# A change to a kernel

A Trainium2 kernel in raw Bass. Each change is traced through the code before it is run; then its result is given, and at the end why.

## The inputs

The reference program's inputs, by name, type and shape:

~~~text
x: float32 [8, 128, 128]
ctx_1024: float32 [8, 128, 128]
g_xattn: float32 [1]
g_ffn: float32 [1]
L0_xattn_wq_w: float32 [128, 128]
L0_xattn_wq_b: float32 [128]
L0_xattn_wk_w: float32 [128, 128]
L0_xattn_wk_b: float32 [128]
L0_xattn_wv_w: float32 [128, 128]
L0_xattn_wv_b: float32 [128]
L0_xattn_wc_w: float32 [128, 128]
L0_xattn_wc_b: float32 [128]
L0_ffn_Wr: float32 [128, 8]
L0_ffn_W1: float32 [8, 128, 512]
L0_ffn_b1: float32 [8, 512]
L0_ffn_W2: float32 [8, 512, 128]
L0_ffn_b2: float32 [8, 128]
~~~

## The kernel

This version passes the check below. Parts that the changes do not touch are left out, as marked.

~~~python
from contextlib import ExitStack
import concourse.bass as bass
from concourse import mybir
ALU = mybir.AluOpType
ACT = mybir.ActivationFunctionType
F32 = mybir.dt.float32
BF16 = mybir.dt.bfloat16
I32 = mybir.dt.int32
U32 = mybir.dt.uint32
AX_X = mybir.AxisListType.X
P = 128
HEADS = 16
EPS = 1e-5
NO_TOKEN = 65535
def gated_block_kernel(nc, x, ctx, kq_params, vcr_params, expert_biases, w1, w2, out):
    B, S, D = x.shape
    E, _, F = w1.shape
    T = B * S
    NT = T // P
    NH = 2
    TH = NT // NH
    W = TH * P
    FC = F // P
    BLOCKS = (T + E * (P - 1)) // P
    RING = 3
    G = BLOCKS // RING
    PACKS = [(0, 1), (1, RING)] + [(RING * g, RING * (g + 1)) for g in range(1, G)]
    WARM = 4
    AHEAD = 2 * RING
    MU, RS, GATE, ID, ROW = D, D + 1, D + 2, D + 3, D + 4
    NB = F + D
    BP, BROWS = 32, 72
    assert S == P and D == P and W == 512 and F == 512 and BLOCKS == G * RING and E == 8
    x_rows = x.rearrange("b p d -> p b d")
    ctx_rows = ctx.rearrange("b p d -> p b d")
    out_rows = out.rearrange("b p d -> (b p) d")
    NONE = E * T
    SLOTS = NONE + P
    COPIES = 5
    assert SLOTS % (P * COPIES) == 0
    slots = nc.dram_tensor("slots", (SLOTS, ROW), F32).ap()
    with ExitStack() as stack:
        def sb(name, shape, dt=F32):
            return stack.enter_context(nc.sbuf_tensor(name, shape, dt))
        def sem(name):
            return stack.enter_context(nc.semaphore(name))
        x_sb = sb("x_sb", [P, NT, D])
        c_sb = sb("c_sb", [P, NT, D])
        kq_sb = sb("kq_sb", [P, 2 * D + 4])
        wk_sb, wq_sb = kq_sb[:, 0:D], kq_sb[:, D:2 * D]
        bk_sb, bq_sb, g_sb = kq_sb[:, 2 * D:2 * D + 1], kq_sb[:, 2 * D + 1:2 * D + 2], kq_sb[:, 2 * D + 2:2 * D + 4]
        vcr_sb = sb("vcr_sb", [P, 3 * D + E + 1])
        wv_sb, wc_sb, wr_sb = vcr_sb[:, 0:D], vcr_sb[:, D:2 * D], vcr_sb[:, 2 * D:2 * D + E]
        bv_sb, bc_sb = vcr_sb[:, 2 * D + E:2 * D + E + 1], vcr_sb[:, 2 * D + E + 1:3 * D + E + 1]
        be_sb = sb("be_sb", [BROWS, NB])
        w2_sb = sb("w2_sb", [P, E, FC, D])
        diff = sb("diff", [P, P])
        ident = sb("ident", [P, P])
# ... lines 59 to 63 left out
        before = sb("before", [P, P], BF16)
        ones = sb("ones", [P, P], BF16)
        rev = sb("rev", [P, E])
        ediff = sb("ediff", [P, E, E])
        not_later = sb("not_later", [P, E, E])
        first_slot = sb("first_slot", [P, BLOCKS])
        row_no = sb("row_no", [BROWS, 1], I32)
        row_low = sb("row_low", [BROWS, 1], I32)
        row_e = sb("row_e", [BROWS, 1])
        expert_slot = sb("expert_slot", [1, TH, E], BF16)
        no_rows = sb("no_rows", [P, SLOTS // P // COPIES * ROW], U32)
        stats = sb("stats", [P, NT, 6])
# ... lines 76 to 82 left out
        rows = sb("rows", [P, NT, ROW])
# ... lines 84 to 98 left out
        stop_of = sb("stop_of", [P, E])
        passed = sb("passed", [P, BLOCKS, E])
        eb_f = sb("eb_f", [P, BLOCKS])
        b_select = sb("b_select", [BROWS, BLOCKS], BF16)
        eb = sb("eb", [1, BLOCKS], I32)
        placed = sb("placed", [P, NT, E])
        pos_f = sb("pos_f", [P, NT])
# ... lines 106 to 108 left out
        start_f = sb("start_f", [1, BLOCKS])
        start = sb("start", [1, BLOCKS], I32)
        pos = sb("pos", [P, NT], I32)
        b_parts = sb("b_parts", [BROWS, NB], BF16)
        b_mid = sb("b_mid", [BROWS, NB], BF16)
        b_rest = sb("b_rest", [BROWS, NB])
        slot_rows = sb("slot_rows", [P, BLOCKS, ROW])
        sx = sb("sx", [P, BLOCKS, D])
        sxT = sb("sxT", [P, BLOCKS, P])
        w1_sb = sb("w1_sb", [P, RING, F])
        hid = sb("hid", [P, RING, FC, P])
        gelu_warm = sb("gelu_warm", [P, 1])
        res = sb("res", [P, BLOCKS, D])
        ps = [stack.enter_context(nc.psum_tensor(f"ps{i}", [P, 512], F32)) for i in range(8)]
        x_in = [sem(f"x_in{h}") for h in range(NH)]
        c_in = [sem(f"c_in{h}") for h in range(NH)]
        kq_in, vcr_in, be_in, w2_in = sem("kq_in"), sem("vcr_in"), sem("be_in"), sem("w2_in")
        slots_cleared, slots_written = sem("slots_cleared"), sem("slots_written")
        rows_in = [sem(f"rows_in{p}") for p in range(len(PACKS))]
        w1_in = [sem(f"w1_in{u}") for u in range(RING)]
        stored = sem("stored")
        diff_made, ident_made, masks_made, ones_made, norow_made, ids_made, iotas_made = (
            sem(n) for n in ("diff_made", "ident_made", "masks_made", "ones_made", "norow_made", "ids_made", "iotas_made"))
        half_made, eps_done, eps2_done = sem("half_made"), sem("eps_done"), sem("eps2_done")
        inv_done, row_made, bsel_done, gbc_done = sem("inv_done"), sem("row_made"), sem("bsel_done"), sem("gbc_done")
        share1_done, qk1_done = sem("share1_done"), sem("qk1_done")
        depth_made, earlier_made = sem("depth_made"), sem("earlier_made")
        (st_done, mv_done, rstd_done, xn_done, cT_ps, cT_done, xnT_ps, xnT_done, k_ps, q_ps, v_ps, sum_ps,
# ... lines 137 to 144 left out
                             "logit_done", "top_done", "below_done", "expo_done", "total_done", "pmax_done",
                             "gate_done", "hit_done", "score_done", "best_done", "onehot_done", "count_ps",
                             "route_step", "eb_done", "place_done", "pos_done"))
        bpart_done, brest_done, rank_ps, start_done, eslot_made, sx_done, sxT_ps, sxT_done, h_ps, hid_done, e_ps, res_done = (
            sem(n) for n in ("bpart_done", "brest_done", "rank_ps", "start_done", "eslot_made", "sx_done", "sxT_ps", "sxT_done", "h_ps", "hid_done", "e_ps", "res_done"))
        def pack_of(b):
            return next(p for p, (a, z) in enumerate(PACKS) if a <= b < z)
        block = stack.enter_context(nc.Block())
        @block.sync
        def _(sp):
            for h in range(NH):
                t = slice(h * TH, (h + 1) * TH)
                sp.dma_start(c_sb[:, t, :], ctx_rows[:, t, :]).then_inc(c_in[h], 16)
                sp.dma_start(x_sb[:, t, :], x_rows[:, t, :]).then_inc(x_in[h], 16)
            sp.dma_start(be_sb[:], expert_biases).then_inc(be_in, 16)
            sp.wait_ge(norow_made, 1)
            sp.dma_start(slots.rearrange("(p c b) r -> p c (b r)", p=P, c=COPIES),
                         no_rows[:].bitcast(F32).unsqueeze(1).broadcast_to([P, COPIES, SLOTS // P // COPIES * ROW]))\
              .then_inc(slots_cleared, 16)
            sp.dma_start(w2_sb[:], w2.rearrange("e (c p) d -> p e c d", p=P)).then_inc(w2_in, 16)
            def load_w1(b, u, used):
                e = sp.value_load(eb[0:1, bass.ds(b, 1)], min_val=0, max_val=E - 1)
                if used is not None:
                    sp.wait_ge(h_ps, used)
                sp.dma_start(w1_sb[:, u, :], w1[bass.ds(e, 1), :, :].rearrange("o d f -> d (o f)")).then_inc(w1_in[u], 16)
            sp.wait_ge(eb_done, 1)
            for u in range(RING):
                load_w1(u, u, None)
            sp.wait_ge(start_done, 1)
            firsts = [sp.value_load(start[0:1, b:b + 1], min_val=0, max_val=NONE) for b in range(AHEAD)]
            sp.wait_ge(slots_written, 16 * NT)
            for b in range(AHEAD):
                sp.dma_start(slot_rows[:, b, :], slots[bass.ds(firsts[b], P), :]).then_inc(rows_in[pack_of(b)], 16)
            with sp.Fori(1, G) as i:
                for u in range(RING):
                    load_w1(RING * i + u, u, RING * i + u - (RING - 1))
        @block.gpsimd
        def _(pool):
            pool.iota(diff[:], [[1, P]], base=P, channel_multiplier=-1,
                      allow_small_or_imprecise_dtypes=True).then_inc(diff_made, 1)
            pool.memset(minus_half[:], -0.5).then_inc(half_made, 1)
            pool.memset(no_rows[:], NO_TOKEN).then_inc(norow_made, 1)
            pool.memset(ones[:], 1.0).then_inc(ones_made, 1)
            pool.iota(rows[:, :, ID].bitcast(I32), [[P, NT]], base=0, channel_multiplier=1).then_inc(ids_made, 1)
            def rstd(h, var, var_done, eps_done, done):
                pool.wait_ge(var_done, (h + 1) * TH)
                pool.tensor_scalar(var, var, EPS, None, ALU.add).then_inc(eps_done, 1)
                pool.wait_ge(eps_done, h + 1)
                pool.tensor_tensor(var, var, minus_half[:], ALU.pow).then_inc(done, 1)
# ... lines 194 to 196 left out
            pool.iota(rev[:], [[-1, E]], base=E, channel_multiplier=0,
                      allow_small_or_imprecise_dtypes=True).then_inc(iotas_made, 1)
            pool.iota(ediff[:], [[1, E], [-1, E]], base=0, channel_multiplier=0,
                      allow_small_or_imprecise_dtypes=True).then_inc(iotas_made, 1)
            pool.iota(first_slot[:], [[P, BLOCKS]], base=0, channel_multiplier=0,
                      allow_small_or_imprecise_dtypes=True).then_inc(iotas_made, 1)
            pool.iota(expert_slot[:], [[0, TH], [T, E]], base=0, channel_multiplier=0,
                      allow_small_or_imprecise_dtypes=True).then_inc(eslot_made, 1)
            pool.iota(row_no[:], [[0, 1]], base=0, channel_multiplier=1).then_inc(iotas_made, 1)
            pool.wait_ge(vcr_in, 16)
            pool.wait_ge(tg_done, 1)
            pool.tensor_scalar(gated_bc[:], bc_sb, tg[:, 0:1], None, ALU.mult).then_inc(gbc_done, 1)
            pool.wait_ge(gbc_done, 1)
            for h in range(NH):
                ts = slice(h * TH, (h + 1) * TH)
                pool.tensor_tensor(xb[:, ts, :], x_sb[:, ts, :], gated_bc[:].unsqueeze(1).broadcast_to([P, TH, D]),
                                   ALU.add).then_inc(xb_done, 1)
            s = slice(0, W)
            pool.wait_ge(inv_done, 1)
            pool.tensor_tensor(share[:, s], kf[:, s], inv[:, s], ALU.mult).then_inc(share_done, 1)
            pool.wait_ge(share_done, 1)
            pool.wait_ge(qf_done, 1)
            pool.tensor_tensor(qk[:, s], qf[:, s], share[:, s], ALU.mult).then_inc(qk_done, 1)
            pool.wait_ge(be_in, 16)
            pool.wait_ge(bpart_done, 1)
            pool.tensor_tensor(b_rest[:], be_sb[:], b_parts[:], ALU.subtract).then_inc(brest_done, 1)
            pool.wait_ge(brest_done, 1)
            pool.wait_ge(bpart_done, 2)
            pool.tensor_tensor(b_parts[2 * BP:BROWS, :], b_rest[2 * BP:BROWS, :], b_mid[2 * BP:BROWS, :],
                               ALU.subtract).then_inc(brest_done, 1)
            pool.wait_ge(brest_done, 2)
            for h in range(NH):
                rstd(h, rows[:, h * TH:(h + 1) * TH, RS], mv2_done, eps2_done, rstd2_done)
            pool.wait_ge(slots_cleared, 16)
            pool.wait_ge(ids_made, 1)
            for t in range(NT):
# ... lines 233 to 235 left out
                pool.indirect_dma_start(
                    out=slots, out_offset=bass.IndirectOffsetOnAxis(ap=pos[:, t:t + 1].bitcast(U32), axis=0),
                    in_=rows[:, t, :], in_offset=None).then_inc(slots_written, 16)
            pool.wait_ge(start_done, 1)
            pool.wait_ge(slots_written, 16 * NT)
            for b in range(AHEAD, BLOCKS):
                first = pool.value_load(start[0:1, b:b + 1], min_val=0, max_val=NONE)
                pool.dma_start(slot_rows[:, b, :], slots[bass.ds(first, P), :]).then_inc(rows_in[pack_of(b)], 16)
            for b in range(BLOCKS):
                pool.wait_ge(res_done, b + 1)
                pool.indirect_dma_start(
                    out=out_rows,
                    out_offset=bass.IndirectOffsetOnAxis(ap=slot_rows[:, b, ID:ID + 1].bitcast(U32), axis=0),
                    in_=res[:, b, :], in_offset=None, bounds_check=T - 1, oob_is_err=False).then_inc(stored, 16)
            pool.wait_ge(stored, 16 * BLOCKS)
        @block.scalar
        def _(act):
            act.dma_start(kq_sb[:], kq_params).then_inc(kq_in, 16)
            act.dma_start(vcr_sb[:], vcr_params).then_inc(vcr_in, 16)
            def copy_ct(h):
                act.wait_ge(cT_ps, h + 1)
                act.activation(cT[:, h * W:(h + 1) * W], ps[4 * h][:], ACT.Copy).then_inc(cT_done, 1)
            def elu_parts(h, ready, bank, exp, relu, bias, done):
                s = slice(h * W, (h + 1) * W)
                act.wait_ge(ready, h + 1)
                act.activation(exp[:, s], bank[:], ACT.Exp, bias=bias).then_inc(done, 1)
                act.activation(relu[:, s], bank[:], ACT.Relu, bias=bias).then_inc(done, 1)
            def copy_xnt(h):
                act.wait_ge(xnT_ps, h + 1)
                act.activation(xnT[:, h * W:(h + 1) * W], ps[4 * h + 1][:], ACT.Copy).then_inc(xnT_done, 1)
            act.wait_ge(kq_in, 16)
            act.activation(tg[:], g_sb, ACT.Tanh).then_inc(tg_done, 1)
            copy_ct(0)
            copy_ct(1)
# ... lines 270 to 272 left out
            copy_xnt(1)
            elu_parts(0, q_ps, ps[3], qexp, qrelu, bq_sb, q_act)
            elu_parts(1, q_ps, ps[7], qexp, qrelu, bq_sb, q_act)
            act.wait_ge(be_in, 16)
            act.activation(b_parts[:], be_sb[:], ACT.Copy).then_inc(bpart_done, 1)
            act.wait_ge(brest_done, 1)
            act.activation(b_mid[:], b_rest[:], ACT.Copy).then_inc(bpart_done, 1)
            act.activation(b_parts[BP:2 * BP, :], b_rest[BP:2 * BP, :], ACT.Copy).then_inc(bpart_done, 1)
            def copy_xn2t(h):
                act.wait_ge(xn2T_ps, h + 1)
                act.activation(xn2T[:, h * W:(h + 1) * W], ps[4 * h + 3][:], ACT.Copy).then_inc(xn2T_done, 1)
            def exp_below(h):
                ts = slice(h * TH, (h + 1) * TH)
                act.wait_ge(below_done, h + 1)
                act.activation(expo[:, ts, :], below[:, ts, :], ACT.Exp).then_inc(expo_done, 1)
            copy_xn2t(0)
            copy_xn2t(1)
            exp_below(0)
            exp_below(1)
            act.wait_ge(expo_done, NH)
            act.activation(gelu_warm[:], expo[:, 0, 0:1], ACT.Gelu)
            def copy_sxt(p):
                a, z = PACKS[p]
                act.wait_ge(sxT_ps, p + 1)
                act.activation(sxT[:, a:z, :],
                               ps[6 + p % 2][:, 0:(z - a) * P].rearrange("p (b s) -> p b s", s=P),
                               ACT.Copy).then_inc(sxT_done, 1)
            def gelu(b, u, read):
                act.wait_ge(h_ps, b + 1)
                if read is not None:
                    act.wait_ge(e_ps, read)
                act.activation(hid[:, u, :, :], ps[u][:].rearrange("p (c s) -> p c s", c=FC),
                               ACT.Gelu).then_inc(hid_done, 1)
            copy_sxt(0)
            copy_sxt(1)
            for u in range(RING):
# ... lines 309 to 318 left out
        def _(dve):
            dve.wait_ge(diff_made, 1)
            dve.tensor_scalar(ident[:], diff[:], float(P), None, ALU.is_equal).then_inc(ident_made, 1)
            dve.tensor_copy(diff_i[:], diff[:]).then_inc(depth_made, 1)
            dve.tensor_scalar(before[:], diff[:], float(P), None, ALU.is_gt).then_inc(masks_made, 1)
            dve.wait_ge(depth_made, 1)
            dve.tensor_scalar(depth_diff[:], diff_i[:], D // HEADS - 1, None, ALU.bitwise_and).then_inc(depth_made, 1)
            dve.wait_ge(depth_made, 2)
            dve.tensor_scalar(same_depth[:], depth_diff[:], 0.0, None, ALU.is_equal).then_inc(depth_made, 1)
            dve.wait_ge(depth_made, 3)
            dve.scalar_tensor_tensor(head_sum[:], diff[:], float(P), same_depth[:], ALU.is_ge, ALU.mult).then_inc(masks_made, 1)
            def mean_var(h, src, stats, pair, st_done, mv_done):
                for t in range(h * TH, (h + 1) * TH):
                    dve.bn_stats(stats[:, t, :], src[:, t, 0:D]).then_inc(st_done, 1)
                for t in range(h * TH, (h + 1) * TH):
                    dve.wait_ge(st_done, t + 1)
                    dve.bn_aggr(pair[:, t, :], stats[:, t, :]).then_inc(mv_done, 1)
            def normalise(h, src, pair, dst, rstd_done, done):
                dve.wait_ge(rstd_done, h + 1)
                for t in range(h * TH, (h + 1) * TH):
                    last = dve.tensor_scalar(dst[:, t, :], src[:, t, 0:D], pair[:, t, 0:1], pair[:, t, 1:2],
                                             ALU.subtract, ALU.mult)
                last.then_inc(done, 1)
# ... lines 342 to 346 left out
            def elu_sum(dst, exp, relu, h, arrived, done):
                s = slice(h * W, (h + 1) * W)
                dve.wait_ge(arrived, 2 * h + 2)
                dve.scalar_tensor_tensor(dst[:, s], exp[:, s], 1.0, relu[:, s], ALU.min, ALU.add).then_inc(done, 1)
            elu_sum(kf, kexp, krelu, 0, k_act, kf_done)
            elu_sum(kf, kexp, krelu, 1, k_act, kf_done)
            for h in range(NH):
                dve.wait_ge(sum_ps, h + 1)
                dve.reciprocal(inv[:, h * W:(h + 1) * W], ps[4 * h][:]).then_inc(inv_done, 1)
                elu_sum(qf, qexp, qrelu, h, q_act, qf_done)
            dve.wait_ge(iotas_made, 4)
            dve.tensor_scalar(not_later[:], ediff[:], 0.0, None, ALU.is_ge).then_inc(earlier_made, 1)
            dve.tensor_scalar(row_low[:], row_no[:], E - 1, None, ALU.bitwise_and).then_inc(row_made, 1)
            dve.wait_ge(row_made, 1)
            dve.tensor_copy(row_e[:], row_low[:]).then_inc(row_made, 1)
            s = slice(W, T)
            dve.wait_ge(inv_done, 2)
            dve.tensor_tensor(share[:, s], kf[:, s], inv[:, s], ALU.mult).then_inc(share1_done, 1)
            dve.wait_ge(share1_done, 1)
            dve.wait_ge(qf_done, 2)
            dve.tensor_tensor(qk[:, s], qf[:, s], share[:, s], ALU.mult).then_inc(qk1_done, 1)
            for h, ready in enumerate((qk_done, qk1_done)):
                s = slice(h * W, (h + 1) * W)
                dve.wait_ge(v_ps, h + 1)
                dve.wait_ge(ready, 1)
                dve.scalar_tensor_tensor(attn[:, s], ps[4 * h + 1][:], bv_sb, qk[:, s], ALU.add, ALU.mult).then_inc(attn_done, 1)
            pair2 = rows[:, :, MU:MU + 2]
            for h in range(NH):
# ... lines 375 to 377 left out
                dve.scalar_tensor_tensor(rows[:, ts, 0:D], ps[4 * h + 2][:].rearrange("p (t d) -> p t d", d=D), tg[:, 0:1],
                                         xb[:, ts, :], ALU.mult, ALU.add).then_inc(x1_done, 1)
                dve.wait_ge(x1_done, h + 1)
                mean_var(h, rows, stats2, pair2, st2_done, mv2_done)
# ... lines 382 to 384 left out
            def choose(h):
# ... lines 386 to 390 left out
                dve.tensor_tensor(hit[:, ts, :], logit, top[:, ts].unsqueeze(2).broadcast_to(te),
                                  ALU.is_equal).then_inc(hit_done, 1)
                dve.tensor_tensor(below[:, ts, :], logit, top[:, ts].unsqueeze(2).broadcast_to(te),
                                  ALU.subtract).then_inc(below_done, 1)
                dve.wait_ge(hit_done, h + 1)
                dve.tensor_tensor(score[:, ts, :], hit[:, ts, :], rev[:].unsqueeze(1).broadcast_to(te),
# ... lines 397 to 402 left out
            def gates(h):
                ts = slice(h * TH, (h + 1) * TH)
                dve.wait_ge(expo_done, h + 1)
                dve.reduce_sum(total[:, ts], expo[:, ts, :], AX_X).then_inc(total_done, 1)
                dve.wait_ge(total_done, h + 1)
                dve.reciprocal(pmax[:, ts], total[:, ts]).then_inc(pmax_done, 1)
                dve.wait_ge(pmax_done, h + 1)
                dve.tensor_scalar(rows[:, ts, GATE], pmax[:, ts], tg[:, 1:2], None, ALU.mult).then_inc(gate_done, 1)
            def positions(h):
                ts = slice(h * TH, (h + 1) * TH)
                rank = ps[4 * h + 1][:, 0:TH * E].rearrange("p (t e) -> p t e", e=E)
                dve.wait_ge(rank_ps, h + 1)
                dve.tensor_tensor(placed[:, ts, :], rank, onehot[:, ts, :], ALU.mult).then_inc(place_done, 1)
                dve.wait_ge(place_done, 2 * h + 1)
                dve.reduce_sum(pos_f[:, ts], placed[:, ts, :], AX_X).then_inc(place_done, 1)
                dve.wait_ge(place_done, 2 * h + 2)
                dve.tensor_copy(pos[:, ts], pos_f[:, ts]).then_inc(pos_done, 1)
# ... lines 420 to 423 left out
            dve.wait_ge(count_ps, 1)
            dve.tensor_scalar(padded[:], ps[0][:, 0:E], float(P - 1), None, ALU.add).then_inc(route_step, 1)
            dve.wait_ge(route_step, 1)
            dve.tensor_scalar(room[:], padded[:], 7, 7, ALU.logical_shift_right, ALU.logical_shift_left).then_inc(route_step, 1)
            dve.wait_ge(route_step, 2)
            dve.wait_ge(earlier_made, 1)
            dve.tensor_tensor(eprod[:], not_later[:], room[:].unsqueeze(1).broadcast_to([P, E, E]), ALU.mult).then_inc(route_step, 1)
            dve.wait_ge(route_step, 3)
            dve.reduce_sum(stop_of[:], eprod[:], AX_X).then_inc(route_step, 1)
            be = [P, BLOCKS, E]
            dve.wait_ge(route_step, 4)
            dve.tensor_tensor(passed[:], stop_of[:].unsqueeze(1).broadcast_to(be),
                              first_slot[:].unsqueeze(2).broadcast_to(be), ALU.is_le).then_inc(route_step, 1)
            dve.wait_ge(route_step, 5)
            dve.reduce_sum(eb_f[:], passed[:], AX_X).then_inc(route_step, 1)
            dve.tensor_tensor(room_before[:], passed[0:1, :, :], room[0:1, :].unsqueeze(1).broadcast_to([1, BLOCKS, E]),
                              ALU.mult).then_inc(route_step, 1)
            dve.wait_ge(route_step, 6)
            dve.tensor_scalar(eb[:], eb_f[0:1, :], float(E - 1), None, ALU.min).then_inc(eb_done, 1)
            dve.wait_ge(route_step, 7)
            dve.reduce_sum(used_before[:], room_before[:], AX_X).then_inc(route_step, 1)
            dve.scalar_tensor_tensor(slot_sum[:], eb_f[0:1, :], float(T), first_slot[0:1, :], ALU.mult, ALU.add).then_inc(route_step, 1)
            dve.wait_ge(route_step, 9)
            dve.tensor_tensor(start_f[:], slot_sum[:], used_before[:], ALU.subtract).then_inc(route_step, 1)
            dve.wait_ge(route_step, 10)
            dve.tensor_scalar(start[:], start_f[:], float(NONE), None, ALU.min).then_inc(start_done, 1)
            dve.wait_ge(row_made, 2)
            dve.tensor_scalar(b_select[:], eb_f[0:BROWS, :], row_e[:], None, ALU.is_equal).then_inc(bsel_done, 1)
            def normalise_slots(p):
                a, z = PACKS[p]
                dve.wait_ge(rows_in[p], 16 * (z - a))
                for b in range(a, z):
                    last = dve.tensor_scalar(sx[:, b, :], slot_rows[:, b, 0:D], slot_rows[:, b, MU:MU + 1],
                                             slot_rows[:, b, RS:RS + 1], ALU.subtract, ALU.mult)
                last.then_inc(sx_done, 1)
            def residual(b, u):
                dve.wait_ge(e_ps, b + 1)
                dve.scalar_tensor_tensor(res[:, bass.ds(b, 1), :].rearrange("p o d -> p (o d)"), ps[3 + u][:, 0:D],
                                         slot_rows[:, bass.ds(b, 1), GATE],
                                         slot_rows[:, bass.ds(b, 1), 0:D].rearrange("p o d -> p (o d)"),
                                         ALU.mult, ALU.add).then_inc(res_done, 1)
            for p in range(len(PACKS) - 2):
                normalise_slots(p)
            for u in range(RING):
# ... lines 468 to 474 left out
        def _(pe):
            def turn(dst, src):
                return pe.transpose(dst, src, ident[:])
            pe.wait_ge(ident_made, 1)
            def turn_c(h):
                pe.wait_ge(c_in[h], 16)
                for t in range(TH):
                    mm = turn(ps[4 * h][:, t * P:(t + 1) * P], c_sb[:, h * TH + t, :])
                mm.then_inc(cT_ps, 1)
            def turn_xn(h):
                pe.wait_ge(xn_done, h + 1)
                for t in range(TH):
                    mm = turn(ps[4 * h + 1][:, t * P:(t + 1) * P], xn[:, h * TH + t, :])
                mm.then_inc(xnT_ps, 1)
            def keys(h):
                pe.wait_ge(cT_done, h + 1)
                pe.matmul(ps[4 * h + 2][:], wk_sb, cT[:, h * W:(h + 1) * W], start=True, stop=True).then_inc(k_ps, 1)
            def queries(h):
                pe.wait_ge(xnT_done, h + 1)
                pe.matmul(ps[4 * h + 3][:], wq_sb, xnT[:, h * W:(h + 1) * W], start=True, stop=True).then_inc(q_ps, 1)
            def sums(h):
                pe.wait_ge(kf_done, h + 1)
                pe.matmul(ps[4 * h][:], head_sum[:], kf[:, h * W:(h + 1) * W], start=True, stop=True).then_inc(sum_ps, 1)
            def values(h):
                pe.matmul(ps[4 * h + 1][:], wv_sb, cT[:, h * W:(h + 1) * W], start=True, stop=True).then_inc(v_ps, 1)
# ... lines 500 to 520 left out
            def turn_xn2(h):
                pe.wait_ge(xn2_done, h + 1)
                for t in range(TH):
                    mm = turn(ps[4 * h + 3][:, t * P:(t + 1) * P], xn2[:, h * TH + t, :])
                mm.then_inc(xn2T_ps, 1)
            def logits(h):
                pe.wait_ge(xn2T_done, h + 1)
                for t in range(TH):
                    mm = pe.matmul(ps[4 * h][:, t * E:(t + 1) * E], xn2T[:, (h * TH + t) * P:(h * TH + t + 1) * P],
                                   wr_sb, start=True, stop=True)
                mm.then_inc(logit_ps, 1)
            def ranks(h):
                R = ps[4 * h + 1]
                a, z = h * TH, (h + 1) * TH
                pe.wait_ge(onehot_done, h + 1)
                pe.matmul(R[:, 0:TH * E], ones[0:1, :], expert_slot[:].rearrange("o t e -> o (t e)"), start=True, stop=False)
                for t in range(z - 1):
                    to = max(t + 1 - a, 0)
                    pe.matmul(R[:, to * E:TH * E].rearrange("p (t e) -> p t e", e=E), ones[:],
                              onehot[:, t:t + 1, :].broadcast_to([P, TH - to, E]),
                              start=False, stop=False, skip_group_check=True)
                pe.matmul(R[:, 0:TH * E], before[:], onehot[:, a:z, :].rearrange("p t e -> p (t e)"),
                          start=False, stop=True).then_inc(rank_ps, 1)
            turn_xn2(0)
            turn_xn2(1)
            logits(0)
            logits(1)
            pe.wait_ge(ones_made, 1)
            pe.wait_ge(eslot_made, 1)
            ranks(0)
            ranks(1)
            for t in range(NT):
                mm = pe.matmul(ps[0][:, 0:E], ones[:], onehot[:, t, :], start=(t == 0), stop=(t == NT - 1))
            mm.then_inc(count_ps, 1)
            def turn_sx(p):
                a, z = PACKS[p]
                pe.wait_ge(sx_done, p + 1)
                if p >= 2:
                    pe.wait_ge(sxT_done, p - 1)
                for b in range(a, z):
                    mm = turn(ps[6 + p % 2][:, (b - a) * P:(b - a + 1) * P], sx[:, b, :])
                mm.then_inc(sxT_ps, 1)
            def hidden(b, u, nth):
                pe.wait_ge(w1_in[u], 16 * nth)
                for c in range(FC):
                    to = ps[u][:, c * P:(c + 1) * P]
                    pe.matmul(to, b_parts[:, c * P:(c + 1) * P], b_select[:, bass.ds(b, 1)].broadcast_to([BROWS, P]),
                              start=True, stop=False)
                    mm = pe.matmul(to, w1_sb[:, u, c * P:(c + 1) * P],
                                   sxT[:, bass.ds(b, 1), :].rearrange("p o s -> p (o s)"), start=False, stop=True)
                mm.then_inc(h_ps, 1)
            def expert(b):
                return pe.value_load(eb[0:1, bass.ds(b, 1)], min_val=0, max_val=E - 1)
            def result(b, u, e, read):
                to = ps[3 + u][:, 0:D]
                if read is not None:
                    pe.wait_ge(res_done, read)
                pe.matmul(to, b_select[:, bass.ds(b, 1)].broadcast_to([BROWS, P]), b_parts[:, F:NB],
                          start=True, stop=False)
                pe.wait_ge(hid_done, b + 1)
                for c in range(FC):
                    mm = pe.matmul(to, hid[:, u, c, :], w2_sb[:, bass.ds(e, 1), c, :].rearrange("p o d -> p (o d)"),
                                   start=False, stop=(c == FC - 1))
                mm.then_inc(e_ps, 1)
            pe.wait_ge(eb_done, 1)
            pe.wait_ge(bsel_done, 1)
            pe.wait_ge(bpart_done, 3)
            pe.wait_ge(brest_done, 2)
            pe.wait_ge(w2_in, 16)
            def keep_warm(arrived, count):
                pe.wait_ge(arrived, count)
                for _ in range(WARM):
                    pe.matmul(ps[3][:], ones[0:BROWS, :], b_parts[:, 0:512], start=True, stop=True)
            keep_warm(w1_in[0], 16)
            keep_warm(w1_in[1], 16)
            keep_warm(slots_written, 16 * NT)
            turn_sx(0)
            pe.wait_ge(sxT_done, 1)
            hidden(0, 0, 1)
            turn_sx(1)
            for b in range(2 * RING):
                e = expert(b)
                pe.wait_ge(sxT_done, pack_of(b + 1) + 1)
                hidden(b + 1, (b + 1) % RING, (b + 1) // RING + 1)
                result(b, b % RING, e, b - (RING - 1) if b >= RING else None)
                if b + 2 < len(PACKS):
                    turn_sx(b + 2)
            pe.wait_ge(sxT_done, len(PACKS))
            with pe.Fori(2, G - 1) as i:
                for u in range(RING):
# ... lines 611 to 619 left out
_OUTS = [((8, 128, 128), 'float32')]
def kernel(**inputs):
# ... lines 622 to 626 left out
    P = 128
    def rows(v):
        return _np.broadcast_to(v, (P, v.shape[-1]))
    def column(v):
        return v.reshape(P, 1)
    biases = _np.concatenate([a['L0_ffn_b1'], a['L0_ffn_b2']], axis=1)
    spaced = _np.zeros((72, biases.shape[1]), biases.dtype)
    for part in range(3):
        spaced[32 * part:32 * part + 8] = biases
    laid = {
        'x': a['x'],
        'ctx': a['ctx_1024'],
        'kq_params': _np.concatenate([a['L0_xattn_wk_w'], a['L0_xattn_wq_w'], column(a['L0_xattn_wk_b']),
                                      column(a['L0_xattn_wq_b']), rows(a['g_xattn']), rows(a['g_ffn'])], axis=1),
        'vcr_params': _np.concatenate([a['L0_xattn_wv_w'], a['L0_xattn_wc_w'], a['L0_ffn_Wr'],
                                       column(a['L0_xattn_wv_b']), rows(a['L0_xattn_wc_b'])], axis=1),
        'expert_biases': spaced,
        'w1': a['L0_ffn_W1'],
        'w2': a['L0_ffn_W2'],
    }
    nc = _bacc.Bacc("TRN2", target_bir_lowering=False, num_devices=1)
    arrays, args = {}, []
    for name, value in laid.items():
        value = _np.ascontiguousarray(value)
        arrays[f"in_{name}_dram"] = value
        args.append(nc.dram_tensor(f"in_{name}_dram", value.shape, _mybir.dt.from_np(value.dtype),
                                   kind="ExternalInput").ap())
    for i, (shape, dtype) in enumerate(_OUTS):
        dt = _mybir.dt.from_np(_np.dtype(dtype))
        args.append(nc.dram_tensor(f"out_{i}_dram", shape, dt, kind="ExternalOutput").ap())
# ... lines 657 to 660 left out
~~~

## The check

Each version is built for the chip and then run in the instruction-level simulator with its race detector on. The run must end, and the outputs must be finite and agree with the reference within bounds. A version can fail by a data race, a semaphore race, a deadlock, NaN or inf, wrong values, a read of memory that it has not written, or a refusal by the build. The simulator fills memory that was never written with NaN and refuses most reads of bytes that still belong to an earlier tile. The race detector takes semaphore waits and drains, with what follows from them, as order. Queue order serves between TensorE's matmuls and transposes, except in the row-tile case below; on another engine it does not order a compute instruction's write after an earlier compute instruction's read, whatever the distance. It also counts as data races, when nothing orders them, two engines on one PSUM bank and 32-partition quadrant, reads included; two matmuls from different row tiles of one tiling mode into one bank and quadrant; and two Pool instructions in which different Q7 cores both read or both write the same 16 partitions, the cores being counted from each operand's start partition. A wait on an engine's compute instruction covers its earlier compute instructions. Most reads of SBUF or PSUM bytes last written under another tensor's name are refused, padding included.

## Change 1, to the kernel above

~~~diff
--- before.py
+++ after.py
@@ -12,7 +12,7 @@
 HEADS = 16
 EPS = 1e-5
 NO_TOKEN = 65535
-def gated_block_kernel(nc, x, ctx, kq_params, vcr_params, expert_biases, w1, w2, out):
+def gated_block_kernel(nc, x, ctx, kq_params, vcr_params, w1, w2, b2, out):
     B, S, D = x.shape
     E, _, F = w1.shape
     T = B * S
@@ -28,8 +28,6 @@
     WARM = 4
     AHEAD = 2 * RING
     MU, RS, GATE, ID, ROW = D, D + 1, D + 2, D + 3, D + 4
-    NB = F + D
-    BP, BROWS = 32, 72
     assert S == P and D == P and W == 512 and F == 512 and BLOCKS == G * RING and E == 8
     x_rows = x.rearrange("b p d -> p b d")
     ctx_rows = ctx.rearrange("b p d -> p b d")
@@ -49,10 +47,11 @@
         kq_sb = sb("kq_sb", [P, 2 * D + 4])
         wk_sb, wq_sb = kq_sb[:, 0:D], kq_sb[:, D:2 * D]
         bk_sb, bq_sb, g_sb = kq_sb[:, 2 * D:2 * D + 1], kq_sb[:, 2 * D + 1:2 * D + 2], kq_sb[:, 2 * D + 2:2 * D + 4]
-        vcr_sb = sb("vcr_sb", [P, 3 * D + E + 1])
+        vcr_sb = sb("vcr_sb", [P, 3 * D + E + 1 + E * FC])
         wv_sb, wc_sb, wr_sb = vcr_sb[:, 0:D], vcr_sb[:, D:2 * D], vcr_sb[:, 2 * D:2 * D + E]
         bv_sb, bc_sb = vcr_sb[:, 2 * D + E:2 * D + E + 1], vcr_sb[:, 2 * D + E + 1:3 * D + E + 1]
-        be_sb = sb("be_sb", [BROWS, NB])
+        b1_sb = vcr_sb[:, 3 * D + E + 1:].rearrange("p (e c) -> p e c", c=FC)
+        b2_sb = sb("b2_sb", [P, E, D])
         w2_sb = sb("w2_sb", [P, E, FC, D])
         diff = sb("diff", [P, P])
         ident = sb("ident", [P, P])
@@ -67,9 +66,6 @@
         ediff = sb("ediff", [P, E, E])
         not_later = sb("not_later", [P, E, E])
         first_slot = sb("first_slot", [P, BLOCKS])
-        row_no = sb("row_no", [BROWS, 1], I32)
-        row_low = sb("row_low", [BROWS, 1], I32)
-        row_e = sb("row_e", [BROWS, 1])
         expert_slot = sb("expert_slot", [1, TH, E], BF16)
         no_rows = sb("no_rows", [P, SLOTS // P // COPIES * ROW], U32)
         stats = sb("stats", [P, NT, 6])
@@ -99,7 +95,6 @@
         stop_of = sb("stop_of", [P, E])
         passed = sb("passed", [P, BLOCKS, E])
         eb_f = sb("eb_f", [P, BLOCKS])
-        b_select = sb("b_select", [BROWS, BLOCKS], BF16)
         eb = sb("eb", [1, BLOCKS], I32)
         placed = sb("placed", [P, NT, E])
         pos_f = sb("pos_f", [P, NT])
@@ -109,20 +104,18 @@
         start_f = sb("start_f", [1, BLOCKS])
         start = sb("start", [1, BLOCKS], I32)
         pos = sb("pos", [P, NT], I32)
-        b_parts = sb("b_parts", [BROWS, NB], BF16)
-        b_mid = sb("b_mid", [BROWS, NB], BF16)
-        b_rest = sb("b_rest", [BROWS, NB])
         slot_rows = sb("slot_rows", [P, BLOCKS, ROW])
         sx = sb("sx", [P, BLOCKS, D])
         sxT = sb("sxT", [P, BLOCKS, P])
         w1_sb = sb("w1_sb", [P, RING, F])
         hid = sb("hid", [P, RING, FC, P])
         gelu_warm = sb("gelu_warm", [P, 1])
+        xb2 = sb("xb2", [P, RING, D])
         res = sb("res", [P, BLOCKS, D])
         ps = [stack.enter_context(nc.psum_tensor(f"ps{i}", [P, 512], F32)) for i in range(8)]
         x_in = [sem(f"x_in{h}") for h in range(NH)]
         c_in = [sem(f"c_in{h}") for h in range(NH)]
-        kq_in, vcr_in, be_in, w2_in = sem("kq_in"), sem("vcr_in"), sem("be_in"), sem("w2_in")
+        kq_in, vcr_in, b2_in, w2_in = sem("kq_in"), sem("vcr_in"), sem("b2_in"), sem("w2_in")
         slots_cleared, slots_written = sem("slots_cleared"), sem("slots_written")
         rows_in = [sem(f"rows_in{p}") for p in range(len(PACKS))]
         w1_in = [sem(f"w1_in{u}") for u in range(RING)]
@@ -130,7 +123,7 @@
         diff_made, ident_made, masks_made, ones_made, norow_made, ids_made, iotas_made = (
             sem(n) for n in ("diff_made", "ident_made", "masks_made", "ones_made", "norow_made", "ids_made", "iotas_made"))
         half_made, eps_done, eps2_done = sem("half_made"), sem("eps_done"), sem("eps2_done")
-        inv_done, row_made, bsel_done, gbc_done = sem("inv_done"), sem("row_made"), sem("bsel_done"), sem("gbc_done")
+        inv_done, gbc_done = sem("inv_done"), sem("gbc_done")
         share1_done, qk1_done = sem("share1_done"), sem("qk1_done")
         depth_made, earlier_made = sem("depth_made"), sem("earlier_made")
         (st_done, mv_done, rstd_done, xn_done, cT_ps, cT_done, xnT_ps, xnT_done, k_ps, q_ps, v_ps, sum_ps,
@@ -145,8 +138,8 @@
                              "logit_done", "top_done", "below_done", "expo_done", "total_done", "pmax_done",
                              "gate_done", "hit_done", "score_done", "best_done", "onehot_done", "count_ps",
                              "route_step", "eb_done", "place_done", "pos_done"))
-        bpart_done, brest_done, rank_ps, start_done, eslot_made, sx_done, sxT_ps, sxT_done, h_ps, hid_done, e_ps, res_done = (
-            sem(n) for n in ("bpart_done", "brest_done", "rank_ps", "start_done", "eslot_made", "sx_done", "sxT_ps", "sxT_done", "h_ps", "hid_done", "e_ps", "res_done"))
+        rank_ps, start_done, eslot_made, sx_done, sxT_ps, sxT_done, h_ps, hid_done, e_ps, xb2_done, res_done = (
+            sem(n) for n in ("rank_ps", "start_done", "eslot_made", "sx_done", "sxT_ps", "sxT_done", "h_ps", "hid_done", "e_ps", "xb2_done", "res_done"))
         def pack_of(b):
             return next(p for p, (a, z) in enumerate(PACKS) if a <= b < z)
         block = stack.enter_context(nc.Block())
@@ -156,16 +149,16 @@
                 t = slice(h * TH, (h + 1) * TH)
                 sp.dma_start(c_sb[:, t, :], ctx_rows[:, t, :]).then_inc(c_in[h], 16)
                 sp.dma_start(x_sb[:, t, :], x_rows[:, t, :]).then_inc(x_in[h], 16)
-            sp.dma_start(be_sb[:], expert_biases).then_inc(be_in, 16)
             sp.wait_ge(norow_made, 1)
             sp.dma_start(slots.rearrange("(p c b) r -> p c (b r)", p=P, c=COPIES),
                          no_rows[:].bitcast(F32).unsqueeze(1).broadcast_to([P, COPIES, SLOTS // P // COPIES * ROW]))\
               .then_inc(slots_cleared, 16)
             sp.dma_start(w2_sb[:], w2.rearrange("e (c p) d -> p e c d", p=P)).then_inc(w2_in, 16)
+            sp.dma_start(b2_sb[:], b2.unsqueeze(0).broadcast_to([P, E, D])).then_inc(b2_in, 16)
             def load_w1(b, u, used):
                 e = sp.value_load(eb[0:1, bass.ds(b, 1)], min_val=0, max_val=E - 1)
                 if used is not None:
-                    sp.wait_ge(h_ps, used)
+                    sp.wait_ge(h_ps, used * FC)
                 sp.dma_start(w1_sb[:, u, :], w1[bass.ds(e, 1), :, :].rearrange("o d f -> d (o f)")).then_inc(w1_in[u], 16)
             sp.wait_ge(eb_done, 1)
             for u in range(RING):
@@ -202,7 +195,6 @@
                       allow_small_or_imprecise_dtypes=True).then_inc(iotas_made, 1)
             pool.iota(expert_slot[:], [[0, TH], [T, E]], base=0, channel_multiplier=0,
                       allow_small_or_imprecise_dtypes=True).then_inc(eslot_made, 1)
-            pool.iota(row_no[:], [[0, 1]], base=0, channel_multiplier=1).then_inc(iotas_made, 1)
             pool.wait_ge(vcr_in, 16)
             pool.wait_ge(tg_done, 1)
             pool.tensor_scalar(gated_bc[:], bc_sb, tg[:, 0:1], None, ALU.mult).then_inc(gbc_done, 1)
@@ -217,14 +209,6 @@
             pool.wait_ge(share_done, 1)
             pool.wait_ge(qf_done, 1)
             pool.tensor_tensor(qk[:, s], qf[:, s], share[:, s], ALU.mult).then_inc(qk_done, 1)
-            pool.wait_ge(be_in, 16)
-            pool.wait_ge(bpart_done, 1)
-            pool.tensor_tensor(b_rest[:], be_sb[:], b_parts[:], ALU.subtract).then_inc(brest_done, 1)
-            pool.wait_ge(brest_done, 1)
-            pool.wait_ge(bpart_done, 2)
-            pool.tensor_tensor(b_parts[2 * BP:BROWS, :], b_rest[2 * BP:BROWS, :], b_mid[2 * BP:BROWS, :],
-                               ALU.subtract).then_inc(brest_done, 1)
-            pool.wait_ge(brest_done, 2)
             for h in range(NH):
                 rstd(h, rows[:, h * TH:(h + 1) * TH, RS], mv2_done, eps2_done, rstd2_done)
             pool.wait_ge(slots_cleared, 16)
@@ -273,11 +257,6 @@
             copy_xnt(1)
             elu_parts(0, q_ps, ps[3], qexp, qrelu, bq_sb, q_act)
             elu_parts(1, q_ps, ps[7], qexp, qrelu, bq_sb, q_act)
-            act.wait_ge(be_in, 16)
-            act.activation(b_parts[:], be_sb[:], ACT.Copy).then_inc(bpart_done, 1)
-            act.wait_ge(brest_done, 1)
-            act.activation(b_mid[:], b_rest[:], ACT.Copy).then_inc(bpart_done, 1)
-            act.activation(b_parts[BP:2 * BP, :], b_rest[BP:2 * BP, :], ACT.Copy).then_inc(bpart_done, 1)
             def copy_xn2t(h):
                 act.wait_ge(xn2T_ps, h + 1)
                 act.activation(xn2T[:, h * W:(h + 1) * W], ps[4 * h + 3][:], ACT.Copy).then_inc(xn2T_done, 1)
@@ -298,11 +277,15 @@
                                ps[6 + p % 2][:, 0:(z - a) * P].rearrange("p (b s) -> p b s", s=P),
                                ACT.Copy).then_inc(sxT_done, 1)
             def gelu(b, u, read):
-                act.wait_ge(h_ps, b + 1)
+                e = act.value_load(eb[0:1, bass.ds(b, 1)], min_val=0, max_val=E - 1)
                 if read is not None:
                     act.wait_ge(e_ps, read)
-                act.activation(hid[:, u, :, :], ps[u][:].rearrange("p (c s) -> p c s", c=FC),
-                               ACT.Gelu).then_inc(hid_done, 1)
+                for c in range(FC):
+                    act.wait_ge(h_ps, b * FC + (c + 1))
+                    act.activation(hid[:, u, c, :], ps[u][:, c * P:(c + 1) * P], ACT.Gelu,
+                                   bias=b1_sb[:, bass.ds(e, 1), c]).then_inc(hid_done, 1)
+            act.wait_ge(vcr_in, 16)
+            act.wait_ge(eb_done, 1)
             copy_sxt(0)
             copy_sxt(1)
             for u in range(RING):
@@ -354,11 +337,8 @@
                 dve.wait_ge(sum_ps, h + 1)
                 dve.reciprocal(inv[:, h * W:(h + 1) * W], ps[4 * h][:]).then_inc(inv_done, 1)
                 elu_sum(qf, qexp, qrelu, h, q_act, qf_done)
-            dve.wait_ge(iotas_made, 4)
+            dve.wait_ge(iotas_made, 3)
             dve.tensor_scalar(not_later[:], ediff[:], 0.0, None, ALU.is_ge).then_inc(earlier_made, 1)
-            dve.tensor_scalar(row_low[:], row_no[:], E - 1, None, ALU.bitwise_and).then_inc(row_made, 1)
-            dve.wait_ge(row_made, 1)
-            dve.tensor_copy(row_e[:], row_low[:]).then_inc(row_made, 1)
             s = slice(W, T)
             dve.wait_ge(inv_done, 2)
             dve.tensor_tensor(share[:, s], kf[:, s], inv[:, s], ALU.mult).then_inc(share1_done, 1)
@@ -447,8 +427,6 @@
             dve.tensor_tensor(start_f[:], slot_sum[:], used_before[:], ALU.subtract).then_inc(route_step, 1)
             dve.wait_ge(route_step, 10)
             dve.tensor_scalar(start[:], start_f[:], float(NONE), None, ALU.min).then_inc(start_done, 1)
-            dve.wait_ge(row_made, 2)
-            dve.tensor_scalar(b_select[:], eb_f[0:BROWS, :], row_e[:], None, ALU.is_equal).then_inc(bsel_done, 1)
             def normalise_slots(p):
                 a, z = PACKS[p]
                 dve.wait_ge(rows_in[p], 16 * (z - a))
@@ -457,11 +435,17 @@
                                              slot_rows[:, b, RS:RS + 1], ALU.subtract, ALU.mult)
                 last.then_inc(sx_done, 1)
             def residual(b, u):
+                e = dve.value_load(eb[0:1, bass.ds(b, 1)], min_val=0, max_val=E - 1)
+                gate = slot_rows[:, bass.ds(b, 1), GATE]
+                dve.scalar_tensor_tensor(xb2[:, u, :], b2_sb[:, bass.ds(e, 1), :].rearrange("p o d -> p (o d)"), gate,
+                                         slot_rows[:, bass.ds(b, 1), 0:D].rearrange("p o d -> p (o d)"),
+                                         ALU.mult, ALU.add).then_inc(xb2_done, 1)
+                dve.wait_ge(xb2_done, b + 1)
                 dve.wait_ge(e_ps, b + 1)
                 dve.scalar_tensor_tensor(res[:, bass.ds(b, 1), :].rearrange("p o d -> p (o d)"), ps[3 + u][:, 0:D],
-                                         slot_rows[:, bass.ds(b, 1), GATE],
-                                         slot_rows[:, bass.ds(b, 1), 0:D].rearrange("p o d -> p (o d)"),
-                                         ALU.mult, ALU.add).then_inc(res_done, 1)
+                                         gate, xb2[:, u, :], ALU.mult, ALU.add).then_inc(res_done, 1)
+            dve.wait_ge(b2_in, 16)
+            dve.wait_ge(eb_done, 1)
             for p in range(len(PACKS) - 2):
                 normalise_slots(p)
             for u in range(RING):
@@ -563,34 +547,27 @@
             def hidden(b, u, nth):
                 pe.wait_ge(w1_in[u], 16 * nth)
                 for c in range(FC):
-                    to = ps[u][:, c * P:(c + 1) * P]
-                    pe.matmul(to, b_parts[:, c * P:(c + 1) * P], b_select[:, bass.ds(b, 1)].broadcast_to([BROWS, P]),
-                              start=True, stop=False)
-                    mm = pe.matmul(to, w1_sb[:, u, c * P:(c + 1) * P],
-                                   sxT[:, bass.ds(b, 1), :].rearrange("p o s -> p (o s)"), start=False, stop=True)
-                mm.then_inc(h_ps, 1)
+                    pe.matmul(ps[u][:, c * P:(c + 1) * P], w1_sb[:, u, c * P:(c + 1) * P],
+                              sxT[:, bass.ds(b, 1), :].rearrange("p o s -> p (o s)"),
+                              start=True, stop=True).then_inc(h_ps, 1)
             def expert(b):
                 return pe.value_load(eb[0:1, bass.ds(b, 1)], min_val=0, max_val=E - 1)
             def result(b, u, e, read):
                 to = ps[3 + u][:, 0:D]
                 if read is not None:
                     pe.wait_ge(res_done, read)
-                pe.matmul(to, b_select[:, bass.ds(b, 1)].broadcast_to([BROWS, P]), b_parts[:, F:NB],
-                          start=True, stop=False)
-                pe.wait_ge(hid_done, b + 1)
                 for c in range(FC):
+                    pe.wait_ge(hid_done, b * FC + (c + 1))
                     mm = pe.matmul(to, hid[:, u, c, :], w2_sb[:, bass.ds(e, 1), c, :].rearrange("p o d -> p (o d)"),
-                                   start=False, stop=(c == FC - 1))
+                                   start=(c == 0), stop=(c == FC - 1))
                 mm.then_inc(e_ps, 1)
             pe.wait_ge(eb_done, 1)
-            pe.wait_ge(bsel_done, 1)
-            pe.wait_ge(bpart_done, 3)
-            pe.wait_ge(brest_done, 2)
             pe.wait_ge(w2_in, 16)
             def keep_warm(arrived, count):
                 pe.wait_ge(arrived, count)
                 for _ in range(WARM):
-                    pe.matmul(ps[3][:], ones[0:BROWS, :], b_parts[:, 0:512], start=True, stop=True)
+                    pe.matmul(ps[3][:].rearrange("p (t s) -> p t s", s=P), ones[:],
+                              ones[:].unsqueeze(1).broadcast_to([P, TH, P]), start=True, stop=True)
             keep_warm(w1_in[0], 16)
             keep_warm(w1_in[1], 16)
             keep_warm(slots_written, 16 * NT)
@@ -629,20 +606,17 @@
         return _np.broadcast_to(v, (P, v.shape[-1]))
     def column(v):
         return v.reshape(P, 1)
-    biases = _np.concatenate([a['L0_ffn_b1'], a['L0_ffn_b2']], axis=1)
-    spaced = _np.zeros((72, biases.shape[1]), biases.dtype)
-    for part in range(3):
-        spaced[32 * part:32 * part + 8] = biases
     laid = {
         'x': a['x'],
         'ctx': a['ctx_1024'],
         'kq_params': _np.concatenate([a['L0_xattn_wk_w'], a['L0_xattn_wq_w'], column(a['L0_xattn_wk_b']),
                                       column(a['L0_xattn_wq_b']), rows(a['g_xattn']), rows(a['g_ffn'])], axis=1),
         'vcr_params': _np.concatenate([a['L0_xattn_wv_w'], a['L0_xattn_wc_w'], a['L0_ffn_Wr'],
-                                       column(a['L0_xattn_wv_b']), rows(a['L0_xattn_wc_b'])], axis=1),
-        'expert_biases': spaced,
+                                       column(a['L0_xattn_wv_b']), rows(a['L0_xattn_wc_b']),
+                                       a['L0_ffn_b1'].reshape(-1, P).T], axis=1),
         'w1': a['L0_ffn_W1'],
         'w2': a['L0_ffn_W2'],
+        'b2': a['L0_ffn_b2'],
     }
     nc = _bacc.Bacc("TRN2", target_bir_lowering=False, num_devices=1)
     arrays, args = {}, []
~~~

### Trace

1. The diff, in order.
 - Signature: `expert_biases` goes, `b2` comes. `NB`, `BP`, `BROWS` go.
 - `vcr_sb` grows by `E * FC` = 32 columns, viewed as `b1_sb` [P, 8, 4]. `be_sb` becomes `b2_sb` [P, 8, 128].
 - `row_no`, `row_low`, `row_e`, `b_select`, `b_parts`, `b_mid`, `b_rest` go. `xb2` [P, 3, 128] comes.
 - Semaphores `be_in`, `row_made`, `bsel_done`, `bpart_done`, `brest_done` go. `b2_in`, `xb2_done` come.
 - SP: the bias load is replaced by a broadcast load of `b2`, and `load_w1` waits `used * FC`.
 - Pool: the `row_no` iota and the bias split go. ACT: the bias split goes, and `gelu` runs in four chunks with a bias and waits `vcr_in`, `eb_done`.
 - DVE: `iotas_made` 4 becomes 3, `residual` writes `xb2` first.
 - PE: `hidden` has four single matmuls, each incrementing `h_ps`. `result` waits per chunk. `keep_warm` takes `ones`.
 - Host: `b1` is laid in `vcr_params`, `b2` is passed as it is.

2. Sizes. BLOCKS = (1024 + 8*127)//128 = 15, G = 5, PACKS = (0,1), (1,3), (3,6), (6,9), (9,12), (12,15). Per partition the new buffers take 4096 + 1536 + 128 = 5760 bytes. The removed `be_sb` and three bias buffers alone took 2560 + 1280 + 1280 + 2560 = 7680. Space falls.

3. Is the host layout of `b1` right? The concatenation is 128 + 128 + 8 + 1 + 128 + 32 = 425 columns, and `vcr_sb` has 384 + 9 + 32 = 425. `reshape(-1, P).T` turns [8, 512] into [128, 32] with column e*4 + c, holding feature c*128 + p on partition p. The hidden chunk c has feature c*128 + p on PSUM partition p, since `w1_sb[:, u, c*P:(c+1)*P]` is stationary. The bias `b1_sb[:, bass.ds(e, 1), c]` is [P, 1] and matches. ACT waits `vcr_in` 16 before it. Closed.

4. Is `b2` written before its read? `b2.unsqueeze(0).broadcast_to([P, E, D])` repeats only the source, which the Trainium skill allows ("DMA: Bandwidth & Descriptors"). DVE has `dve.wait_ge(b2_in, 16)` before `residual`. `eb` is read by DVE and ACT through `value_load` after `eb_done` 1. Closed.

5. `iotas_made`: three iotas remain (`rev`, `ediff`, `first_slot`), each adding 1. The wait for 3 can be met only by all three. Every wait on a removed semaphore in the printed lines went with its block.

6. Does `xb2` get overwritten while still read? Block b writes slot u, then reads it in the second `scalar_tensor_tensor`. Block b+3 writes it again, and DVE queue order does not serve. Block 0: the write makes `xb2_done` 1, the read follows. Block 1: the write makes it 2 and `dve.wait_ge(xb2_done, b + 1)` waits for 2. That wait is on a DVE instruction after block 0's read, so it covers the read. Block 3's write comes later. The same holds for blocks 6 and 14. The read after write within a block is closed by the same wait.

7. The first statement of `residual` reads `slot_rows` before the `e_ps` wait. `normalise_slots` for packs 0 to 3 (blocks 0 to 8) waits `rows_in` beforehand. For pack 4, PE issues `hidden(9)` before `result(8)`, so `residual(8)` would never finish unless pack 4 was normalised before it on DVE. Hence `rows_in[4]` is waited before block 9, and pack 5 likewise before block 12. The lines themselves are left out, but this order follows.

8. `load_w1` counts. Block 3 uses `used` = 3*1 + 0 - 2 = 1, so `h_ps` >= 4, which is all four matmuls of block 0, the last user of slot 0. Block 14: `used` = 12, `h_ps` >= 48, all of block 11. Right.

9. `result` counts: `hid_done` >= b*4 + c + 1, and ACT increments it once per chunk. Block 0 waits 1, 2, 3, 4. The first matmul has `start=(c == 0)`, the rest accumulate in `ps[3 + u]`. `keep_warm` writes 4 x 128 = 512 columns of `ps[3]` from `ones`, made before by `ones_made`. Legal, and the later `start` overwrites it.

10. Now the chunked hidden layer. PE:
 `pe.matmul(ps[u][:, c * P:(c + 1) * P], ..., start=True, stop=True).then_inc(h_ps, 1)`
 ACT:
 `act.wait_ge(h_ps, b * FC + (c + 1))` then `act.activation(hid[:, u, c, :], ps[u][:, c * P:(c + 1) * P], ...)`.
 `ps[u]` is one tensor of 512 fp32, one 2 KiB bank. All four chunks lie in that bank on all four quadrants. Question: can ACT read chunk 0 while PE writes chunk 1? The page "PSUM — Partial Sum Buffer" says a different address in the same bank and quadrant still collides.

11. Block 0 first. ACT issues `copy_sxt(1)` before the gelus. It waits `sxT_ps` >= 2, and PE raises that in `turn_sx(1)`, after `hidden(0, 0, 1)`. The wait covers the earlier PE matmuls, so block 0's four writes are done before gelu(0). Block 0 is closed. Step 10's suspicion therefore needs a later block.

12. Middle blocks. PE's trip b runs `hidden(b + 1)`, `result(b)`, then `turn_sx(b + 2)` while b + 2 < 6, that is b = 0 to 3. A copy of pack b+1 placed before gelu(b) on ACT would cover `hidden(b)` up to block 4: `turn_sx(5)` follows `hidden(4)`. The ACT lines placing these copies are partly left out, so blocks 1 to 4 may be covered.

13. Block 5. PE's trip b = 4 issues `hidden(5, 2, 2)`: four matmuls into `ps[2]`, raising `h_ps` from 20 to 21, 22, 23, 24, with no wait between them. There is no turn after it, since 4 + 2 is not less than 6. ACT's gelu(5) waits `h_ps` >= 21, then reads `ps[2][:, 0:128]`. Its other wait, on `e_ps` for reuse of `hid` slot 2, concerns block 2, that is count 3, which precedes `hidden(5)`. No pack copy remains whose turn comes after `hidden(5)`. So matmuls c = 1, 2, 3 into `ps[2]` are unordered with ACT's read of chunk 0.

14. The last blocks. In the `Fori` loops no turns exist; block 14 has ACT waiting 57, 58, 59, 60 in `ps[2]` while PE writes chunk c + 1 of that bank. The same pair is open for blocks 6 to 14. The old `h_ps` increment came after the last matmul of a block and closed this; the new one does not.

15. Weighing. The biases, `xb2`, weight reuse and counts close. No deadlock: ACT waits only for chunks that PE issues without waiting for that block's gelu. Values would come right if engines did not collide. The fault is the PSUM bank shared by PE's next chunk write and ACT's gelu read, certain by block 5 from the waits printed, possible from block 1. The forecast is a data race of the PSUM bank kind.

Verdict before the run: it fails with a data race (chance of passing: 4 in 100).

### Result

The version failed with a data race.

~~~text
PsumBankConflict: PSUM bank conflict (core 0): Activation READ(ps2) and the earlier PE WRITE(ps2) both use PSUM bank 2, partitions 0-31, and nothing orders them: the earlier instruction is PE instruction #137 and engine Activation is only synchronized with PE instructions through #134.
Prior Instruction I-1770 :  PE Matmult out=[dt.float32@ps2_set+384:[[512, 128], [1, 128]]] in=[dt.float32@sxT_set+640:[[1920, 128], [1, 128]], dt.float32@w1_sb_set+1408:[[1536, 128], [1, 128]]] start_tensor_calc=True stop_tensor_calc=True tile_size=(128, 128) tile_position=(0, 0)  update:S[h_ps]++1
Current Instruction I-811 : ACT Activation out=[dt.float32@hid_set+1024:[[1536, 128], [1, 128]]] in=[dt.float32@ps2_set:[[512, 128], [1, 128]], dt.float32@vcr_sb_set:R[Activation_tmp_809][[425, 128], [4, 1]], 1, 0] func=ActivationFunctionType.Gelu  update:S[hid_done]++1
~~~

## Trying a fix

Step 13 found it. PE #137 writes chunk 3 of `ps2` (+384) for block 5: `sxT_set+640` is 5 * 128. ACT reads chunk 0, synchronised only through #134, the block's first matmul. The per-chunk `h_ps` wait is at fault; the read needs all four increments.

~~~diff
--- before.py
+++ after.py
@@ -281,6 +281,6 @@
                 if read is not None:
                     act.wait_ge(e_ps, read)
+                act.wait_ge(h_ps, b * FC + FC)
                 for c in range(FC):
-                    act.wait_ge(h_ps, b * FC + (c + 1))
                     act.activation(hid[:, u, c, :], ps[u][:, c * P:(c + 1) * P], ACT.Gelu,
                                    bias=b1_sb[:, bass.ds(e, 1), c]).then_inc(hid_done, 1)
~~~

Every gelu now waits for the block's fourth matmul, so PE has left bank `ps[u]` before ACT reads it. PE returns to that bank three blocks later, after `result` has waited for all four `hid_done` increments. The increments and the counts in `load_w1` stay valid. PE issues `hidden(b)` without needing gelu(b), so no deadlock arises. Space is unchanged. The remaining risk is a second fault in the new `residual` or in left-out loops, which seems small. Chance of passing: 91 in 100.

The patched version passed the check.

The run confirms that one wait for `b * FC + FC` clears the reported conflict and that the unchanged counts in `load_w1` end without deadlock; the patched version was not run on a chip. The patch cures the fault. It gives up the overlap of a block's first gelu with its later `hidden` matmuls, which the shared bank forbids, and keeps the per-chunk `hid_done` waits in `result`. No other printed place needs mending.

## Why change 1 failed

The rule is printed in the check and in the Trainium skill's PSUM page: a TensorE write beside a ScalarE read of one bank and quadrant raises `PSUM_COLLISION` and mostly returns wrong data.

Before the change, one `mm.then_inc(h_ps, 1)` after the last chunk and `act.wait_ge(h_ps, b + 1)` kept ACT off the bank until all writes were done. A chip would be harmed where the two overlap (not run).

The trace in hindsight. The forecast was right. Steps 10 and 13 decided it, and both hold.

Step 12 left blocks 1 to 4 open because the ACT lines that place the copies are partly left out. The first report being at block 5 fits their being covered, likely. Step 7 (`hidden(9)` before `result(8)`) and step 14 (blocks 6 to 14) lean on left-out loop lines; the failing run stopped earlier and settles neither. The patched version has no such pair in any block, by its `h_ps` wait.

To carry over. When a change splits one completion signal into one per chunk, check whether the chunks share a PSUM bank and quadrant: if they do, a reader on another engine must wait for the last matmul into that bank, unless something else orders them.
